# A change to a kernel

A Trainium2 kernel in raw Bass. Each change is traced through the code before it is run; then its result is given, and at the end why.

## The inputs

From the reference program:

~~~python
kernel_name = 'mk_gnn_resnorm_d2_gnn_r8_1f0eac'
~~~

The reference program's inputs, by name, type and shape:

~~~text
x: float32 [6250, 256]
src: int32 [206250]
dst: int32 [206250]
L0_gnn_Wq: float32 [256, 256]
L0_gnn_Wk: float32 [256, 256]
L0_gnn_Wv: float32 [256, 256]
L0_gnn_O_w: float32 [256, 256]
L0_gnn_O_b: float32 [256]
L0_gnn_ln1_w: float32 [256]
L0_gnn_ln1_b: float32 [256]
L0_gnn_f1_w: float32 [256, 512]
L0_gnn_f1_b: float32 [512]
L0_gnn_f2_w: float32 [512, 256]
L0_gnn_f2_b: float32 [256]
L0_gnn_ln2_w: float32 [256]
L0_gnn_ln2_b: float32 [256]
L0_gnn_gru_w_ih: float32 [256, 768]
L0_gnn_gru_w_hh: float32 [256, 768]
L0_gnn_gru_b_ih: float32 [768]
L0_gnn_gru_b_hh: float32 [768]
L1_gnn_W: float32 [256, 256]
L1_gnn_a: float32 [512]
~~~

## The kernel

This version passes the check below. Parts that the changes do not touch are left out, as marked.

~~~python
from contextlib import ExitStack, contextmanager
import numpy as np
import concourse.bass as bass
from concourse import mybir
F32 = mybir.dt.float32
F32R = mybir.dt.float32r
BF16 = mybir.dt.bfloat16
F16 = mybir.dt.float16
I32 = mybir.dt.int32
ALU = mybir.AluOpType
ACT = mybir.ActivationFunctionType
AX = mybir.AxisListType
P = 128
N_NODES = 6250
N_EDGES = 206250
D = 256
# ... lines 17 to 21 left out
TILES = -(-N_NODES // P)
GROUP = 7
GROUPS = TILES // GROUP
HALF = GROUP * P // 2
ROWS = TILES * P
# ... lines 27 to 31 left out
HT = D + 2
EPS = 1e-5
SCORE_SCALE = float(D_HEAD) ** -0.5
# ... lines 35 to 40 stand in the diff
def upto(g, n):
    return GROUP * g + n + 1
def tile_rows(g, n):
    return bass.ds(g * (GROUP * P) + n * P, P)
class Kit:
    def __init__(self, nc, ctx, whole=None):
        self.nc, self.ctx, self.sems = nc, ctx, []
        self.whole = whole or self
    def sb(self, name, shape, dt=F32):
        return self.ctx.enter_context(self.nc.sbuf_tensor(name, shape, dt))
    def ps(self, name, shape, dt=F32):
        return self.ctx.enter_context(self.nc.psum_tensor(name, shape, dt))
    def sem(self, name):
        self.sems.append(self.ctx.enter_context(self.nc.semaphore(name)))
        return self.sems[-1]
    def pool_dma_sem(self, name):
        return self.whole.sem(name)
    @contextmanager
    def stage(self, last=False):
        with ExitStack() as ctx:
            kit = Kit(self.nc, ctx, self.whole)
            yield kit
            if last:
                return
            with self.nc.Block() as block:
                @block.gpsimd
                def _(pool):
                    numbers = sorted(sem.num for sem in kit.sems)
                    first = numbers[0]
                    for n, following in zip(numbers, numbers[1:] + [None]):
                        if following != n + 1:
                            pool.sem_clear(range(first, n + 1))
                            first = following
def lasting(nc, kit):
    c = {"ident": kit.sb("ident", [P, P]), "half": kit.sb("minus_half", [P, 1]), "flag": kit.sb("edges_irregular", [1, 1], I32),
         "st": kit.sb("s_and_t", [P, TILES, 2])}
# ... lines 77 to 88 left out
class UpdateWeights:
    FIRST_WORDS = KC * D + 4 * D + 4 * KC + KC * D_FFN + FC
    def __init__(self, nc, kit, tmp, w):
        def sb(name, shape):
            return tmp.enter_context(nc.sbuf_tensor(name, shape, F32))
        self.w = w
        self.wo, self.rows, self.norms = sb("wo", [P, KC, D]), sb("rows", [P, 4, D]), sb("norms", [P, 2, 2, KC])
# ... lines 96 to 103 left out
    def load_first(self, nc, sp):
        sp.dma_start(self.wo[:], split_rows(self.w["O_w"])).then_inc(self.first_in, 16)
        for j, name in enumerate(("O_b", "ln1_w", "ln1_b", "f2_b")):
            sp.dma_start(self.rows[:, j, :], self.w[name].partition_broadcast(P)).then_inc(self.first_in, 16)
# ... lines 108 to 113 left out
    def load_rest(self, nc, sp):
        for name, dst in (("f2_w", self.f2[:]), ("gru_w_hh", self.whh), ("L1_W", self.w1[:, :, 0:D]),
                          ("gru_w_ih", self.gru[:, :, 0:3 * D])):
            sp.dma_start(dst, split_rows(self.w[name])).then_inc(self.rest_in, 16)
        sp.dma_start(self.a, self.w["L1_a"].partition_broadcast(P)).then_inc(self.rest_in, 16)
        for name, dst in (("gru_b_ih", self.bih), ("gru_b_hh", self.bhh)):
            with nc.allow_non_contiguous_dma("a few hundred bias values, once"):
                sp.dma_start(dst[:], self.w[name].rearrange("(m p) -> p m", p=P)).then_inc(self.rest_in, 16)
    def fold(self, nc, dve):
# ... lines 123 to 125 left out
        nc.vector.tensor_tensor(g[:, :, 0:2 * D], g[:, :, 0:2 * D], self.whh[:, :, 0:2 * D], ALU.add).then_inc(self.folded, 1)
        nc.vector.tensor_tensor(self.brz[:], self.bih[:, 0:4], self.bhh[:, 0:4], ALU.add).then_inc(self.folded, 1)
        n = 3
        for k in range(KC):
            for j in range(2):
                nc.vector.tensor_tensor(self.junk, self.w1[:, k, 0:D], self.a[:, j * D:(j + 1) * D], ALU.mult).then_inc(self.folded, 1)
                n += 1
                dve.wait_ge(self.folded, n)
                nc.vector.tensor_reduce(self.w1[:, k, D + j:D + j + 1], self.junk, AX.X, ALU.add).then_inc(self.folded, 1)
# ... lines 135 to 139 left out
def tile_steps(eng, step, delay):
    for T in range(PASS):
        step(T, T % QUAD)
    with eng.Fori(1, LAST_TILE // PASS) as i:
        for u in range(PASS):
# ... lines 145 to 151 stand in the diff
        def ps(name, shape):
            return tmp.enter_context(nc.psum_tensor(name, shape, F32))
# ... lines 154 to 161 stand in the diff
        prod = sb("qk_products", [P, N_HEADS, N_HEADS, D_HEAD])
        av = sb("av_products", [P, 2, N_HEADS, N_HEADS, D_HEAD])
# ... lines 164 to 170 stand in the diff
        qkv_in_psum, k_ready, v_ready = kit.sem("qkv_in_psum"), kit.sem("k_ready"), kit.sem("v_ready")
        products, reduced, maxed = kit.sem("qk_products_done"), kit.sem("scores_reduced"), kit.sem("scores_maxed")
        shifted, exped = kit.sem("scores_shifted"), kit.sem("scores_exped")
        summed, inverted, probs = kit.sem("probs_summed"), kit.sem("probs_inverted"), kit.sem("probs_ready")
        av_ready, x1_ready = kit.sem("av_products_ready"), kit.sem("x1_ready")
        x1_summed, weighted = kit.sem("x1_summed"), kit.sem("values_weighted")
        LEFT = N_HEADS - 2
# ... lines 178 to 183 stand in the diff
            if not isinstance(t, int) or t >= slots:
                eng.wait_ge(sem, t + 1 - slots)
        def part(k, t):
# ... lines 187 to 192 stand in the diff
                def step(T, u):
                    if is_tile(T):
                        free(sp, xT_in_psum, T, QUAD)
                        sp.dma_start(xt[:, u, :], x[rows(T), :]).then_inc(x_loaded[u], 16)
                    if isinstance(T, int) and T == 0:
                        for j, name in enumerate(("Wq", "Wk", "Wv")):
                            sp.dma_start(wqkv[:, :, j * D:(j + 1) * D], split_rows(w[name])).then_inc(w_loaded, 16)
                    if isinstance(T, int) and T == QUAD - 1:
                        lines["load_next"](sp)
                lines["load_dst"](sp)
                tile_steps(sp, step, 0)
                lines["first_ends"](sp)
            @block.tensor
            def _(pe):
                def step(T, u):
                    if isinstance(T, int) and T == 3:
                        lines["count_lines"](pe)
                    if isinstance(T, int) and T == 4:
                        lines["next_lines"](pe)
                    t, s = T - 6, u % 2
                    if is_tile(t):
                        if isinstance(T, int) and t == 0:
                            pe.wait_ge(minus_ready, 1)
                        pe.wait_ge(high, T - 5)
                        nc.tensor.matmul(x1_sum[:, s:s + 1, 0:D], minus[:], part(0, t), start=False, stop=True,
                                         skip_group_check=True).then_inc(less_high, 1)
                    if is_tile(T):
                        pe.wait_ge(x_loaded[u], 16 * (T // QUAD) + 16 if isinstance(T, int) else (T - u) * (16 // QUAD) + 16)
                        free(pe, v_ready, T, 2)
                        for k in range(KC):
                            last = nc.tensor.transpose(tpv[:, u % 2, k * P:(k + 1) * P], xt[:, u, k * P:(k + 1) * P],
                                                       c["ident"][:])
                        last.then_inc(xT_in_psum, 1)
                    t, s = T - 1, (u - 1) % 2
                    if is_tile(t):
# ... lines 228 to 234 left out
                        for k in range(KC):
                            last = nc.tensor.matmul(tpv[:, s, D:2 * D], xT[:, s, k * P:(k + 1) * P], wqkv[:, k, 2 * D:3 * D],
                                                    start=(k == 0), stop=(k == KC - 1))
                        last.then_inc(qkv_in_psum, 1)
                    t, s = T - 4, u % 2
                    if is_tile(t):
                        pe.wait_ge(av_ready, T - 3)
                        free(pe, low, t, 2)
                        for g in range(LEFT):
                            last = nc.tensor.matmul(x1_sum[:, s, 0:D], c["ident"][:], av[:, s, g].rearrange("p h d -> p (h d)"),
                                                    start=(g == 0), stop=(g == LEFT - 1))
                        last.then_inc(x1_summed, 1)
                tile_steps(pe, step, 6)
                lines["sum_bad"](pe)
            @block.scalar
            def _(act):
                def step(T, u):
# ... lines 252 to 258 stand in the diff
                        nc.scalar.copy(xT[:, u % 2, :], tpv[:, u % 2, 0:D]).then_inc(xT_ready, 1)
                    t, q = T - 1, (u - 1) % QUAD
                    if is_tile(t):
                        act.wait_ge(qkv_in_psum, T)
                        free(act, products, t, 2)
                        nc.scalar.copy(keys[:, q % 2, :], pqk[:, q % 2, D:2 * D]).then_inc(k_ready, 1)
                    if is_tile(T - 2):
                        act.wait_ge(shifted, T - 1)
                        q = (u - 2) % QUAD
                        nc.scalar.activation(sc[:, q], sc[:, q], ACT.Exp, scale=SCORE_SCALE).then_inc(exped, 1)
# ... lines 269 to 274 stand in the diff
                        act.wait_ge(x1_summed, T - 4)
                        if not isinstance(T, int):
                            act.wait_ge(x1_stored[q], (T - u) * (16 // QUAD) - (16 if u >= 1 else 32))
# ... lines 278 to 284 stand in the diff
                for n in range(QUAD):
                    act.wait_ge(x1_stored[n], 16 * len(range(n, TILES, QUAD)))
            @block.gpsimd
            def _(pool):
                def step(T, u):
                    if isinstance(T, int) and T == 3:
                        lines["first_gather"](pool)
                    t, q = T - 2, (u - 2) % QUAD
                    if is_tile(t):
                        pool.wait_ge(inverted, T - 1)
                        nc.gpsimd.tensor_tensor(sc[:, q], sc[:, q], rs[:, q % 2].unsqueeze(2).broadcast_to([P, N_HEADS, N_HEADS]),
                                                ALU.mult).then_inc(probs, 1)
# ... lines 297 to 302 left out
                        nc.gpsimd.tensor_tensor(av[:, q % 2], p_b, v_b, ALU.mult).then_inc(weighted, 1)
                        pool.wait_ge(weighted, T - 1)
                        nc.gpsimd.tensor_tensor(av[:, q % 2, 0:2], av[:, q % 2, 0:2], av[:, q % 2, LEFT:N_HEADS],
                                                ALU.add).then_inc(av_ready, 1)
# ... lines 307 to 309 left out
            def _(dve):
                def step(T, u):
                    a, qa, b, qb = T - 1, (u - 1) % QUAD, T - 2, (u - 2) % QUAD
                    if is_tile(a):
# ... lines 314 to 319 left out
                        nc.vector.tensor_tensor(prod[:], q_b, k_b, ALU.mult).then_inc(products, 1)
                    if isinstance(T, int) and T == 2:
                        lines["first_lines"](dve)
                    if isinstance(T, int) and T == 3:
                        lines["spans"](dve)
                    if is_tile(b):
                        dve.wait_ge(exped, T - 1)
                        free(dve, probs, b, 2)
                        nc.vector.tensor_reduce(sm[:, qb % 2], sc[:, qb], AX.X, ALU.add).then_inc(summed, 1)
                    if is_tile(a):
                        dve.wait_ge(products, T)
                        free(dve, shifted, a, 2)
                        nc.vector.tensor_reduce(raw[:, qa % 2, 0:N_HEADS * N_HEADS].rearrange("p (h g) -> p h g", h=N_HEADS), prod[:],
                                                AX.X, ALU.add).then_inc(reduced, 1)
# ... lines 334 to 336 left out
                    if is_tile(a):
                        dve.wait_ge(reduced, T)
                        free(dve, shifted, a, 2)
                        scores = raw[:, qa % 2, 0:N_HEADS * N_HEADS].rearrange("p (h g) -> p h g", h=N_HEADS)
                        nc.vector.tensor_reduce(mx[:, qa % 2], scores, AX.X, ALU.max).then_inc(maxed, 1)
                    if is_tile(a):
                        dve.wait_ge(maxed, T)
                        free(dve, av_ready, a, QUAD)
# ... lines 345 to 354 stand in the diff
    with eng.Fori(0, (GROUPS - 1) // 2) as i:
        for k in range(2):
            body(2 * i + 1 + k)
def hold(eng, sem, value, least=1):
    if isinstance(value, int):
# ... lines 360 to 364 left out
def group_rows(g):
    return bass.ds(g * (GROUP * P), GROUP * P)
def order(steps):
    out = []
    for step in steps.split():
        name, at = step.split(":")
        shift = 1 if at.endswith("+1") else -1 if at.endswith("-1") else 0
        out.append((name, int(at[:-2] if shift else at), shift))
# ... lines 373 to 404 left out
TURN_AT, SUM_AT, HALF_AT = ({s: i for i, s in enumerate(steps)} for steps in (TURNS, SUMS, HALVES))
def update_rows(nc, kit, c, w, x, x1, agg, xmid_out, table_out, over, st_kept, flagged, norm_sems, prefetch):
    with ExitStack() as tmp:
        def sb(name, shape, dt=F32):
            return tmp.enter_context(nc.sbuf_tensor(name, shape, dt))
        def ps(name, shape):
            return tmp.enter_context(nc.psum_tensor(name, shape, F32))
# ... lines 412 to 423 left out
        x1t, agt = (sb(f"u_{s}", [P, GROUP, D]) for s in ("x1", "agg"))
# ... lines 425 to 483 left out
        def tensor(pe):
            pe.wait_ge(over, 1)
            def turn(g, what, n, src):
# ... lines 487 to 490 left out
                for k in range(KC):
                    last = nc.tensor.transpose(tp[:, use % 2, k * P:(k + 1) * P], src[:, n, k * P:(k + 1) * P], c["ident"][:])
                last.then_inc(turned[what], 1)
            def rows_matmul(g, what, n, lhsT, rhs, chunks, cols, summed):
# ... lines 495 to 499 left out
                for k in range(chunks):
                    last = nc.tensor.matmul(mo[:, use % 2, 0:cols], lhsT[:, k, n * P:(n + 1) * P], rhs[:, k, :], start=(k == 0),
                                            stop=(k == chunks - 1))
                last.then_inc(summed, 1)
            def half_matmul(g, what, n, w, col, src, half, summed):
# ... lines 505 to 513 left out
                for k in range(KC):
                    last = nc.tensor.matmul(hf[:, use % 4, 0:HALF], w[:, k, col:col + P],
# ... lines 516 to 518 left out
            for g, what, n in in_order(UPDATE_TENSOR):
# ... lines 520 to 551 left out
                elif what == "gru":
# ... lines 553 to 556 left out
                    for k in range(KC):
                        last = nc.tensor.transpose(tp[:, use % 2, k * P:(k + 1) * P], nT[:, k, n * P:(n + 1) * P], c["ident"][:])
# ... lines 559 to 567 left out
            nc.tensor.matmul(tp[0:1, 0, 0:P], ends[:, 2:3], c["ident"][:], start=True, stop=True).then_inc(st_turned, 1)
        def scalar(act):
# ... lines 570 to 574 left out
            def scaled(g, what, n, dst, norm):
                act.wait_ge(turned[what], upto(g, n))
                for k in range(KC):
                    last = nc.scalar.activation(dst[:, k, n * P:(n + 1) * P], tp[:, TURN_AT[g, what, n] % 2, k * P:(k + 1) * P],
                                                ACT.Identity, bias=weights.norms[:, norm, 1, k:k + 1],
                                                scale=weights.norms[:, norm, 0, k:k + 1])
# ... lines 581 to 754 left out
class EdgeWalk:
    def __init__(self, kit, tmp, nc, name, weighted, bank, like=None):
        def sb(what, shape, dt=F32):
            return tmp.enter_context(nc.sbuf_tensor(f"{name}_{what}", shape, dt))
# ... lines 759 to 762 left out
        self.rows, self.old, self.recv = sb("rows", [P, self.cols]), sb("old", [P, self.cols]), sb("recv", [P, HT])
# ... lines 764 to 767 left out
        self.to_f, self.to = sb("to_f", [P, 1]), sb("to", [P, 1], I32)
        self.sums = bank
# ... lines 770 to 853 left out
        nc.gpsimd.indirect_dma_start(out, bass.IndirectOffsetOnAxis(ap=k.to[:, 0:1], axis=0), k.old[:], None) \
# ... lines 855 to 904 left out
WINDOW = 2
WPT = P // WINDOW
CHUNKS = -(-ROWS // (2 * WINDOW * P)) * 2
LAST_CHUNK = CHUNKS * P
REACH = SLOTS * P
# ... lines 910 to 912 left out
LINES = EPP // EROW
# ... lines 914 to 918 left out
def compare(nc, out, numbers, values, op):
    pairs = out.rearrange("p q (c b) -> p q c b", b=2)
    shape = list(pairs.shape)
    return nc.vector.tensor_tensor(pairs, numbers.rearrange("p (c b) -> p c b", b=2).unsqueeze(1).broadcast_to(shape),
                                   paired(values, shape[2]), op)
class ChunkEnds:
    def __init__(self, memory, whole):
# ... lines 926 to 928 left out
        self.high = memory.sb("e_high", [P, REACH], I32)
        self.rel, self.square = memory.sb("e_rel", [P, REACH]), memory.sb("e_rel_squared", [P, REACH])
        self.found, self.ends = memory.sb("e_found", [P, 2, REACH], F16), memory.sb("edge_ends", [P, 2, P], F16)
        self.fetched = whole.pool_dma_sem("e_fetched")
    def gather(self, nc, pairs, idx):
        nc.gpsimd.indirect_dma_start(self.pair[:].rearrange("p e x -> p (e x)"), None, pairs,
                                     bass.IndirectOffsetOnAxis(ap=idx, axis=0)).then_inc(self.fetched, 16)
    def split_high(self, nc, split):
        nc.vector.tensor_scalar(self.high[:], self.pair[:, :, 0], 7, None, ALU.logical_shift_right).then_inc(split, 1)
    def split_low(self, nc, split):
        nc.vector.scalar_tensor_tensor(out=self.found[:, 0], in0=self.high[:], scalar=-float(P), in1=self.pair[:, :, 0],
                                       op0=ALU.mult, op1=ALU.add).then_inc(split, 1)
    def place(self, nc, middle, split):
        nc.vector.tensor_scalar(self.rel[:], self.pair[:, :, 1], middle, None, ALU.add).then_inc(split, 1)
    def square_place(self, nc, split):
        nc.vector.tensor_tensor(self.square[:], self.rel[:], self.rel[:], ALU.mult).then_inc(split, 1)
    def key(self, nc, split):
        nc.vector.scalar_tensor_tensor(out=self.rel[:], in0=self.high[:], scalar=float(WINDOW), in1=self.rel[:],
                                       op0=ALU.mult, op1=ALU.add).then_inc(split, 1)
    def own_keys(self, nc, split):
        nc.vector.scalar_tensor_tensor(out=self.found[:, 1], in0=self.square[:], scalar=WINDOW * WINDOW / 4, in1=self.rel[:],
                                       op0=ALU.is_lt, op1=ALU.mult).then_inc(split, 1)
    def store(self, sp, found, stored):
# ... lines 952 to 972 stand in the diff
    same_ready, compared, fewer_ready = kit.sem("e_same_ready"), kit.sem("e_compared"), kit.sem("e_fewer_ready")
    counted, line0_ready, idx_ready = kit.sem("e_counted"), kit.sem("e_line0_ready"), kit.sem("e_idx_ready")
# ... lines 975 to 980 stand in the diff
    def load_next(sp):
        sp.dma_start(d1[:], dst[1:EDGES + 1].rearrange("(p e) -> p e", p=P)).then_inc(d1_in, 16)
    def first_ends(sp):
        sp.wait_ge(split, 6)
        chunk.store(sp, found, found_stored)
        sp.wait_ge(found_stored, 16)
        chunk.load(sp, found, ends_loaded)
        sp.wait_ge(ends_loaded, 16)
    def constants(pool):
        nc.gpsimd.iota(numbers[:], [[1, P]], base=0, channel_multiplier=0,
                       allow_small_or_imprecise_dtypes=True).then_inc(consts, 1)
        nc.gpsimd.iota(first_node[:], [[WINDOW * P, CHUNKS]], base=0, channel_multiplier=WINDOW,
# ... lines 993 to 1005 left out
    def search(dve):
        dve.wait_ge(consts, 8)
        nc.vector.tensor_scalar(chunk.middle[:], first_node[:], -1.0, -(WINDOW - 1) / 2, ALU.mult, ALU.add).then_inc(sets, 1)
# ... lines 1009 to 1019 left out
        compare(nc, fewer[:], numbers[:, 0:CHUNKS], above[:], ALU.is_gt).then_inc(fewer_ready, 1)
        for a, b in pieces:
            compare(nc, less[:, a:b], numbers[:], within[:, a:b], ALU.is_gt).then_inc(compared, 1)
    def first_lines(dve):
        dve.wait_ge(counted, 1)
        nc.vector.tensor_scalar(line0[:], pc, 1.0, 0.0, ALU.subtract, ALU.max).then_inc(line0_ready, 1)
        dve.wait_ge(line0_ready, 1)
        nc.vector.tensor_scalar(chunk.idx[:], line0[:], float(EDGES // EROW - RPW), None, ALU.min).then_inc(idx_ready, 1)
    def spans(dve):
        dve.wait_ge(nexts_ready, 1)
        n = CHUNKS - 1
        nc.vector.scalar_tensor_tensor(out=late[:, 0:n], in0=line0[:, 0:n], scalar=-1.0, in1=pn, op0=ALU.mult,
                                       op1=ALU.add).then_inc(bad_ready, 1)
    def first_chunk(dve):
        dve.wait_ge(chunk.fetched, 16)
        chunk.split_high(nc, split)
        chunk.place(nc, chunk.middle[:, 0:1], split)
        dve.wait_ge(split, 2)
        chunk.split_low(nc, split)
        chunk.square_place(nc, split)
        dve.wait_ge(split, 4)
        chunk.key(nc, split)
        dve.wait_ge(split, 5)
        chunk.own_keys(nc, split)
    def judge(dve):
        n = CHUNKS - 1
        dve.wait_ge(d1_in, 16)
# ... lines 1047 to 1059 stand in the diff
        dve.wait_ge(verdict_ready, 1)
        nc.vector.tensor_copy(c["flag"][:], verdict[:])
    def count_lines(pe):
# ... lines 1063 to 1067 left out
        for n, (a, b) in enumerate(pieces):
            pe.wait_ge(compared, n + 1)
            for l in range(a, b):
                last = nc.tensor.matmul(pc, less[:, l, :], same[:, l, :], start=False, stop=(l == LINES - 1))
        last.then_inc(counted, 1)
    def next_lines(pe):
        pe.wait_ge(line0_ready, 1)
        nc.tensor.matmul(pn, next_one[:], line0[:, 0:CHUNKS - 1], start=True, stop=False)
        nc.tensor.matmul(pn, wrap[:], line0[:, 1:CHUNKS], start=False, stop=True).then_inc(nexts_ready, 1)
# ... lines 1077 to 1083 stand in the diff
BATCHES = WPT // BATCH
STRIDE = 128
EACH = TILES // BATCHES
assert BATCHES * BATCH == WPT and EACH * BATCHES < TILES and KEYS <= STRIDE
def count_and_sum(nc, kit, c, x1_parts, dst, src, x1, agg, counts, pairs, found, chunk, over, prefetch):
    with ExitStack() as tmp:
        def sb(name, shape, dt=F32):
# ... lines 1091 to 1099 stand in the diff
        walk = EdgeWalk(kit, tmp, nc, "l0", False, pagg[:, 0, :])
        picked, split = kit.sem("b_chunk_picked"), kit.sem("b_chunk_split")
        found_stored, ends_loaded = kit.sem("b_found_stored"), kit.sem("b_ends_loaded")
# ... lines 1103 to 1105 left out
        summed, half_kept = kit.sem("b_summed"), kit.sem("b_half_kept")
        sums_ready = [kit.sem(f"b_sums_ready{k}") for k in range(2)]
# ... lines 1108 to 1117 left out
        def next_chunk(s, k, build):
            return build and k == 0 and not (isinstance(s, int) and s == TILES - 1)
        def chunk_of(s, i):
            return 0 if isinstance(s, int) and s == 0 else i + 1
        def older(s, k, i):
            return None if isinstance(s, int) and s < 2 else (bass.ds((s - 2) * P, P), i - k)
        def sync(sp):
            flag = sp.value_load(c["flag"][0:1, 0:1], min_val=0, max_val=1)
            with sp.If(flag == 0):
                def step(s, k, i, build, use):
                    if use:
                        o = 1 - k
                        rows = bass.ds((s - 1) * P, P)
                        sp.wait_ge(kept, BATCHES * s)
                        sp.dma_start(counts[rows, :], c16[:, o].rearrange("p t w -> p (t w)")).then_inc(c16_stored[o], 16)
                    if older(s, k, i):
                        rows, n = older(s, k, i)
                        sp.wait_ge(sums_ready[k], n + 1)
                        sp.dma_start(agg[rows, :], sums[:, k, :]).then_inc(sums_stored[k], 16)
# ... lines 1137 to 1160 left out
        def gpsimd(pool):
            flag = pool.value_load(c["flag"][0:1, 0:1], min_val=0, max_val=1)
            with pool.If(flag == 0):
# ... lines 1164 to 1167 left out
                def step(s, k, i, build, use):
                    if build:
# ... lines 1170 to 1173 left out
                        for j in range(2):
                            last = nc.gpsimd.tensor_copy(ends[:, k, j], chunk.ends[:, j, k * WPT:(k + 1) * WPT].unsqueeze(2)
                                                         .broadcast_to([P, WPT, 2]))
                        last.then_inc(ends_ready, 1)
                    if next_chunk(s, k, build):
# ... lines 1179 to 1181 left out
                        nc.gpsimd.tensor_copy(chunk.idx_now[:], chunk.idx[:, bass.ds(t + 1, 1)]).then_inc(picked, 1)
                        nc.gpsimd.tensor_copy(chunk.middle_now[:], chunk.middle[:, bass.ds(t + 1, 1)]).then_inc(picked, 1)
                        hold(pool, picked, 2 * t + 2)
                        chunk.gather(nc, pairs, chunk.idx_now[:, 0:1])
                steps(pool, step)
            with pool.Else():
                edge_walk_pool(nc, pool, walk, x1, agg)
# ... lines 1189 to 1191 left out
        def vector(dve):
            flag = dve.value_load(c["flag"][0:1, 0:1], min_val=0, max_val=1)
            with dve.If(flag == 0):
                dve.wait_ge(consts, 2)
                nc.vector.tensor_scalar(keys[:], keys[:], (WINDOW - 1) / 2, None, ALU.subtract).then_inc(consts, 1)
# ... lines 1197 to 1204 stand in the diff
                        dve.wait_ge(picked, 2 * t + 2)
                        chunk.split_high(nc, split)
                        chunk.place(nc, chunk.middle_now[:, 0:1], split)
                    elif b == 4:
                        dve.wait_ge(split, SPLITS * t + 2)
                        if not isinstance(t, int) or t >= 1:
                            dve.wait_ge(found_stored, 16 * t)
                        chunk.split_low(nc, split)
                    elif b == 5:
                        chunk.square_place(nc, split)
                    elif b == 6:
                        dve.wait_ge(split, SPLITS * t + 4)
                        chunk.key(nc, split)
                    elif b == 7:
                        dve.wait_ge(split, SPLITS * t + 5)
                        chunk.own_keys(nc, split)
# ... lines 1221 to 1237 left out
                dve.wait_ge(sums_ready[0], (TILES + 1) // 2)
# ... lines 1239 to 1241 left out
        def tensor(pe):
            flag = pe.value_load(c["flag"][0:1, 0:1], min_val=0, max_val=1)
            with pe.If(flag == 0):
                def step(s, k, i, build, use):
                    o = 1 - k
                    def use_source_tile(hi):
# ... lines 1248 to 1254 stand in the diff
                    for b in range(BATCHES):
                        if build:
                            pe.wait_ge(hot, BATCHES * s + b + 1)
# ... lines 1258 to 1263 left out
                        if use and b % 2 == 1:
                            for hi in range(EACH * (b - 1), EACH * (b + 1)):
                                use_source_tile(hi)
                    if use:
                        for hi in range(EACH * BATCHES, TILES):
                            use_source_tile(hi)
# ... lines 1270 to 1272 left out
        def scalar(act):
            flag = act.value_load(c["flag"][0:1, 0:1], min_val=0, max_val=1)
            with act.If(flag == 0):
                def step(s, k, i, build, use):
                    o = 1 - k
                    for b in range(BATCHES if build else 0):
                        act.wait_ge(built, BATCHES * s + b + 1)
                        if b == 0 and use:
                            act.wait_ge(summed, s - 1)
# ... lines 1282 to 1293 stand in the diff
        return {"sync": sync, "tensor": tensor, "scalar": scalar, "gpsimd": gpsimd, "vector": vector, "walk": walk}
def weigh_and_sum(nc, kit, c, src, dst, table, counts, sums, xmid, out, st_kept, flagged, norm_sems, first_walk, prefetch):
    cols = GROUP * P
    slots = 4
    with ExitStack() as tmp:
        def sb(name, shape, dt=F32):
            return tmp.enter_context(nc.sbuf_tensor(name, shape, dt))
        high, low = sb("d_rows_high", [P, TILES, HT], F32R), sb("d_rows_low", [P, TILES, HT], F32R)
# ... lines 1302 to 1307 left out
        acc = tmp.enter_context(nc.psum_tensor("d_acc", [P, GROUP + 1, 512], F32))
        walk = EdgeWalk(kit, tmp, nc, "l1", True, acc[:, 0, :], like=first_walk)
        sb("d_beyond_update", [P, P])
        xm, y = sb("d_xmid", [P, GROUP, HT]), sb("d_y", [P, GROUP, HT])
        cnt = sb("d_counts", [P, GROUP, cols], F16)
# ... lines 1313 to 1365 left out
        def sync(sp):
# ... lines 1367 to 1395 left out
            with sp.Else():
                edge_walk_sync(nc, sp, walk, src, dst, sums)
                sp.wait_ge(walk.s_stored, 16 * EDGE_TILES)
                def rows(J):
# ... lines 1400 to 1503 left out
        def keep_spread(act, q):
            act.wait_ge(spread, q + 1)
            at = spread_cols(q)
            nc.scalar.activation(s_exp[:, at], acc[:, GROUP, 0:at.stop - at.start], ACT.Exp,
                                 scale=-(1.0 - ALPHA)).then_inc(s_ready, 1)
        def scalar(act):
# ... lines 1510 to 1516 left out
            with act.If(flag == 0):
                def round_rows(m):
                    act.wait_ge(one_set, m // GROUP + 1)
                    act.wait_ge(exp_t, 2)
                    nc.scalar.activation(high[:, m, :], staged[m // GROUP % 2][:, m % GROUP, :], ACT.Copy,
                                         scale=t_scale[:, m:m + 1]).then_inc(high_ready, 1)
# ... lines 1523 to 1566 left out
        def spread_sources(pe, q):
            if q >= 1:
                pe.wait_ge(s_ready, q)
            for t in range(q * per, min(TILES, (q + 1) * per)):
                col = t % per * P
                last = nc.tensor.matmul(acc[:, GROUP, col:col + P], c["st"][:, t, 0:1].broadcast_to([P, P]), c["ident"][:],
                                        start=True, stop=True)
            last.then_inc(spread, 1)
        def tensor(pe):
# ... lines 1576 to 1579 left out
            with pe.If(flag == 0):
# ... lines 1581 to 1585 left out
                def body(J, together=TOGETHER):
                    for t in range(together):
# ... lines 1588 to 1591 left out
                        for r in range(GROUP):
                            if t == 0 and (not isinstance(J, int) or J >= 1):
                                pe.wait_ge(kept, J * GROUP + r + 1 - GROUP)
                            last = products(t, r)
                        last.then_inc(used, 1)
                    pe.wait_ge(low_ready, TILES)
                    pe.wait_ge(split, J * TILES + TILES)
                    for r in range(GROUP):
                        for t in range(together, TILES):
                            last = products(t, r)
                            if r == GROUP - 1:
                                last.then_inc(used, 1)
                        if r < GROUP - 1:
                            last.then_inc(done, 1)
# ... lines 1606 to 1616 left out
def build(nc, a, out):
    w = {n: a["L0_gnn_" + n] for n in _WEIGHTS}
    w["L1_W"], w["L1_a"] = a["L1_gnn_W"], a["L1_gnn_a"]
    def scratch(name, shape):
        return nc.dram_tensor(name, shape, F32, kind="Internal").ap()
    x1, xmid = scratch("x1_table", [ROWS, D]), scratch("xmid", [ROWS, D])
    table = scratch("node_table", [ROWS, HT])
    agg, sums = scratch("agg", [ROWS + P, D]), scratch("sums", [ROWS + P, HT])
    counts = nc.dram_tensor("edge_counts", [ROWS, ROWS], F16, kind="Internal").ap()
    found = nc.dram_tensor("edges_found", [P, 2 * REACH], F16, kind="Internal").ap()
    with ExitStack() as ctx:
        kit = Kit(nc, ctx)
        c = lasting(nc, kit)
        with ExitStack() as held:
# ... lines 1631 to 1645 stand in the diff
                prefetch = {}
                counting = count_and_sum(nc, k, c, parts, a["dst"], a["src"], x1, agg, counts, a["pairs"], found, chunk, over, prefetch)
                held.close()
                updating = update_rows(nc, k, c, w, a["x"], x1, agg, xmid, table, over, st_kept, flagged, norm_sems, prefetch)
                weighing = weigh_and_sum(nc, k, c, a["src"], a["dst"], table, counts, sums, xmid, out, st_kept, flagged, norm_sems,
# ... lines 1651 to 1698 left out
~~~

## The check

Each version is built for the chip and then run in the instruction-level simulator with its race detector on. The run must end, and the outputs must be finite and agree with the reference within bounds. A version can fail by a data race, a semaphore race, a deadlock, NaN or inf, wrong values, a read of memory that it has not written, or a refusal by the build. The simulator fills memory that was never written with NaN and refuses most reads of bytes that still belong to an earlier tile.

## Change 1, to the kernel above

~~~diff
--- before.py
+++ after.py
@@ -35,6 +35,9 @@
 ALPHA = 0.2
 TINY = 1.2e-38
 SPAN = 40.0
+X1_SCALE = 256.0
+LOW_SCALE = 2048.0
+V_LIMIT = 128.0
 assert TILES == GROUPS * GROUP and GROUPS % 2 == 1
 def before(g, n, slots):
     return GROUP * g + max(0, n - slots + 1)
@@ -145,7 +148,7 @@
             step(PASS * i + u, u % QUAD)
     for T in range(LAST_TILE, TILES + delay):
         step(T, T % QUAD)
-def attention_rows(nc, kit, c, w, x, x1_out, dst, pairs, found, chunk, early, parts_after):
+def attention_rows(nc, kit, c, w, x, x1_out, dst, pairs, found, chunk, parts):
     with ExitStack() as tmp:
         def sb(name, shape, dt=F32):
             return tmp.enter_context(nc.sbuf_tensor(name, shape, dt))
@@ -154,8 +157,8 @@
         tpv, pqk = ps("q_tp_and_v", [P, 2, 512]), ps("p_qk", [P, 2, 512])
         raw = ps("p_scores", [P, 2, 512])
         x1_sum = ps("p_x1", [P, 2, 512])
-        lines = find_lines(nc, kit, Kit(nc, tmp, kit.whole), early, c, chunk, dst, pairs, found, x1_sum, raw, parts_after)
-        parts = lines["parts"]
+        v_squares = sb("v_squares", [P, TILES])
+        lines = find_lines(nc, kit, Kit(nc, tmp, kit.whole), c, chunk, dst, pairs, found, x1_sum, raw, v_squares)
         wqkv = sb("wqkv", [P, KC, 3 * D])
         xt, xT = sb("qx", [P, QUAD, D]), sb("qxT", [P, 2, D])
         keys, v = sb("k_rows", [P, 2, D]), sb("v", [P, QUAD, D])
@@ -164,7 +167,8 @@
         sc = sb("scores", [P, QUAD, N_HEADS, N_HEADS])
         mx, sm, rs = (sb(s, [P, 2, N_HEADS]) for s in ("score_max", "prob_sum", "prob_rsum"))
         x1 = sb("x1_tile", [P, QUAD, D])
-        minus = sb("minus_ident", [P, P], F32R)
+        minus = sb("minus_ident", [P, P], F16)
+        v_junk = sb("v_squared", [P, D])
         w_loaded = kit.sem("wqkv_loaded")
         x_loaded = [kit.sem(f"q_x_loaded{n}") for n in range(QUAD)]
         xT_in_psum, xT_ready = kit.sem("q_xT_in_psum"), kit.sem("q_xT_ready")
@@ -178,6 +182,7 @@
         x1_stored = [kit.sem(f"x1_stored{n}") for n in range(QUAD)]
         high, low = kit.sem("x1_high"), kit.sem("x1_low")
         minus_ready, less_high = kit.sem("minus_ident_ready"), kit.sem("x1_less_high")
+        v_judged = kit.sem("v_squares_summed")
         def is_tile(t):
             return not isinstance(t, int) or 0 <= t < TILES
         def free(eng, sem, t, slots):
@@ -187,6 +192,8 @@
             return parts[:, t:t + 1, k, :] if isinstance(t, int) else parts[:, bass.ds(t, 1), k, :]
         def rows(t):
             return bass.ds(t * P, P)
+        def square_of(t):
+            return v_squares[:, t:t + 1] if isinstance(t, int) else v_squares[:, bass.ds(t, 1)]
         with nc.Block() as block:
             @block.sync
             def _(sp):
@@ -252,7 +259,8 @@
                     t, s = T - 6, u % 2
                     if is_tile(t):
                         act.wait_ge(less_high, T - 5)
-                        nc.scalar.copy(part(1, t), x1_sum[:, s:s + 1, 0:D]).then_inc(low, 1)
+                        nc.scalar.activation(part(1, t), x1_sum[:, s:s + 1, 0:D], ACT.Copy,
+                                             scale=X1_SCALE * LOW_SCALE).then_inc(low, 1)
                     if is_tile(T):
                         act.wait_ge(xT_in_psum, T + 1)
                         free(act, qkv_in_psum, T, 2)
@@ -269,6 +277,9 @@
                     t, q = T - 1, (u - 1) % QUAD
                     if is_tile(t):
                         free(act, av_ready, t, QUAD)
+                        act.wait_ge(v_judged, T - 1)
+                        nc.scalar.activation(v_junk[:], tpv[:, q % 2, D:2 * D], ACT.Square,
+                                             accum_out=square_of(t)).then_inc(v_judged, 1)
                         nc.scalar.copy(v[:, q, :], tpv[:, q % 2, D:2 * D]).then_inc(v_ready, 1)
                     t, q = T - 5, (u - 1) % QUAD
                     if is_tile(t):
@@ -278,7 +289,8 @@
                         elif t >= QUAD:
                             act.wait_ge(x1_stored[q], 16 * (t // QUAD))
                         nc.scalar.copy(x1[:, q, :], x1_sum[:, q % 2, 0:D]).then_inc(x1_ready, 1)
-                        nc.scalar.copy(part(0, t), x1_sum[:, q % 2:q % 2 + 1, 0:D]).then_inc(high, 1)
+                        nc.scalar.activation(part(0, t), x1_sum[:, q % 2:q % 2 + 1, 0:D], ACT.Copy,
+                                             scale=X1_SCALE).then_inc(high, 1)
                         act.wait_ge(x1_ready, T - 4)
                         act.dma_start(x1_out[rows(t), :], x1[:, q, :]).then_inc(x1_stored[q], 16)
                 tile_steps(act, step, 6)
@@ -345,10 +357,11 @@
                         nc.vector.tensor_tensor(sc[:, qa], raw[:, qa % 2, 0:N_HEADS * N_HEADS].rearrange("p (h g) -> p h g", h=N_HEADS),
                                                 mx[:, qa % 2].unsqueeze(2).broadcast_to([P, N_HEADS, N_HEADS]),
                                                 ALU.subtract).then_inc(shifted, 1)
-                nc.vector.tensor_scalar(minus[:], c["ident"][:], -1.0, None, ALU.mult).then_inc(minus_ready, 1)
+                nc.vector.tensor_scalar(minus[:], c["ident"][:], -1.0 / X1_SCALE, None, ALU.mult).then_inc(minus_ready, 1)
                 lines["search"](dve)
                 tile_steps(dve, step, 2)
                 lines["first_chunk"](dve)
+                dve.wait_ge(v_judged, TILES)
                 lines["judge"](dve)
 def group_steps(eng, body):
     body(0)
@@ -952,21 +965,21 @@
         sp.dma_start(found, self.found[:].rearrange("p j e -> p (j e)")).then_inc(stored, 16)
     def load(self, sp, found, loaded):
         sp.dma_start_transpose(self.ends[:], found).then_inc(loaded, 16)
-def find_lines(nc, kit, held, tmp, c, chunk, dst, pairs, found, bank, last_bank, parts_after):
+def find_lines(nc, kit, held, c, chunk, dst, pairs, found, bank, last_bank, v_squares):
     def sb(name, shape, dt=F32):
-        return tmp.enter_context(nc.sbuf_tensor(name, shape, dt))
+        return held.sb(name, shape, dt)
     above_i, within_i = sb("e_above_i", [P, LINES], I32), sb("e_within_i", [P, LINES], I32)
     above, within = sb("e_above", [P, LINES, 2], F16), sb("e_within", [P, LINES, 2], F16)
     numbers = sb("e_numbers", [P, P], F16)
     same, fewer = sb("e_same", [P, LINES, CHUNKS], BF16), sb("e_fewer", [P, LINES, CHUNKS], BF16)
     less, onesb = sb("e_less", [P, LINES, P], BF16), sb("e_ones_bf", [P, P], BF16)
-    parts = parts_after()
     d0, d1 = held.sb("e_dst", [P, EPP], I32), held.sb("e_dst_next", [P, EPP], I32)
     falls, fall = held.sb("e_falls", [P, EPP], BF16), held.sb("e_fall", [P, 1])
     line0, first_node = held.sb("e_line0", [P, CHUNKS]), held.sb("e_first_node", [P, CHUNKS])
     real, late = held.sb("e_real", [P, CHUNKS]), held.sb("e_late", [P, CHUNKS])
     next_one, wrap = held.sb("e_next_one", [P, P]), held.sb("e_wrap", [P, P])
     ones, bad, verdict = held.sb("e_ones", [P, 1]), held.sb("e_bad", [P, 2]), held.sb("e_verdict", [1, 1])
+    v_largest = held.sb("e_v_largest", [P, 1])
     pc, pn, pf = bank[:, 0, 0:CHUNKS], bank[:, 1, 0:CHUNKS - 1], last_bank[0:1, 0, 0:1]
     d0_in, d1_in, consts = kit.sem("e_dst_loaded"), kit.sem("e_dst_next_loaded"), kit.sem("e_consts")
     lines_split, halves, sets = kit.sem("e_lines_split"), kit.sem("e_lines_paired"), kit.sem("e_limits_set")
@@ -975,6 +988,7 @@
     split, found_stored, ends_loaded = kit.sem("e_split"), kit.sem("e_found_stored"), kit.sem("e_ends_loaded")
     falls_ready, bad_ready, bad_summed = kit.sem("e_falls_ready"), kit.sem("e_bad_ready"), kit.sem("e_bad_summed")
     nexts_ready, verdict_ready = kit.sem("e_next_lines"), kit.sem("e_verdict_ready")
+    v_range = kit.sem("e_v_range")
     pieces = [(a, min(a + LINES_AT_ONCE, LINES)) for a in range(0, LINES, LINES_AT_ONCE)]
     def load_dst(sp):
         sp.dma_start(d0[:], dst[0:EDGES].rearrange("(p e) -> p e", p=P)).then_inc(d0_in, 16)
@@ -1047,13 +1061,18 @@
         nc.vector.tensor_tensor(falls[:], d0[:], d1[:], ALU.is_gt).then_inc(falls_ready, 1)
         dve.wait_ge(falls_ready, 1)
         nc.vector.tensor_reduce(fall[:], falls[:], AX.X, ALU.add).then_inc(falls_ready, 1)
+        nc.vector.tensor_reduce(v_largest[:], v_squares[:], AX.X, ALU.max).then_inc(v_range, 1)
+        dve.wait_ge(v_range, 1)
+        dve.wait_ge(falls_ready, 2)
+        nc.vector.scalar_tensor_tensor(out=fall[:], in0=v_largest[:], scalar=V_LIMIT * V_LIMIT, in1=fall[:], op0=ALU.is_gt,
+                                       op1=ALU.add).then_inc(falls_ready, 1)
         dve.wait_ge(bad_ready, 1)
         nc.vector.scalar_tensor_tensor(out=late[:, 0:n], in0=late[:, 0:n], scalar=float(RPW - 1), in1=real[:, 0:n],
                                        op0=ALU.is_gt, op1=ALU.mult).then_inc(bad_ready, 1)
         dve.wait_ge(bad_ready, 2)
         nc.vector.tensor_reduce(bad[:, 0:1], late[:, 0:n], AX.X, ALU.add).then_inc(bad_ready, 1)
         dve.wait_ge(bad_ready, 3)
-        dve.wait_ge(falls_ready, 2)
+        dve.wait_ge(falls_ready, 3)
         nc.vector.tensor_tensor(bad[:, 1:2], bad[:, 0:1], fall[:], ALU.add).then_inc(bad_ready, 1)
         dve.wait_ge(bad_summed, 1)
         nc.vector.tensor_scalar(verdict[:], pf, 1.0, None, ALU.min).then_inc(verdict_ready, 1)
@@ -1077,7 +1096,7 @@
     def sum_bad(pe):
         pe.wait_ge(bad_ready, 4)
         nc.tensor.matmul(pf, bad[:, 1:2], ones[:], start=True, stop=True).then_inc(bad_summed, 1)
-    return {"parts": parts, "load_dst": load_dst, "load_next": load_next, "first_ends": first_ends, "constants": constants,
+    return {"load_dst": load_dst, "load_next": load_next, "first_ends": first_ends, "constants": constants,
             "first_gather": first_gather, "search": search, "first_lines": first_lines, "first_chunk": first_chunk,
             "spans": spans, "judge": judge, "count_lines": count_lines, "next_lines": next_lines, "sum_bad": sum_bad}
 BATCH = 8
@@ -1091,9 +1110,9 @@
             return tmp.enter_context(nc.sbuf_tensor(name, shape, dt))
         nodes, keys = sb("b_nodes", [P, P], F16), sb("b_keys", [P, KEYS], F16)
         ends = sb("b_ends", [P, 2, 2, WPT, 2], F16)
-        ca = sb("b_counts", [P, 2, TILES, P], F32R)
         lo1, key1 = sb("b_lo_hot", [P, 2, BATCH, P], BF16), sb("b_key_hot", [P, 2, BATCH, KEYS], BF16)
-        c16 = sb("b_counts_16", [P, 2, TILES, P], F16)
+        sb("b_over_update", [P, 4 * TILES, P])
+        c16 = sb("b_counts", [P, 2, TILES, P], F16)
         sums = sb("b_sums", [P, 2, D])
         pcnt = tmp.enter_context(nc.psum_tensor("b_pcounts", [P, 2, BATCH, STRIDE], F32))
         pagg = tmp.enter_context(nc.psum_tensor("b_pagg", [P, 2, 512], F32))
@@ -1197,8 +1216,8 @@
                 dve.wait_ge(consts, 3)
                 def add_halves(o, copied):
                     dve.wait_ge(half_kept, copied)
-                    nc.vector.tensor_tensor(sums[:, o, :], pagg[:, o, D:2 * D], sums[:, o, :], ALU.add) \
-                        .then_inc(sums_ready[o], 1)
+                    nc.vector.scalar_tensor_tensor(out=sums[:, o, :], in0=pagg[:, o, D:2 * D], scalar=1.0 / (X1_SCALE * LOW_SCALE),
+                                                   in1=sums[:, o, :], op0=ALU.mult, op1=ALU.add).then_inc(sums_ready[o], 1)
                 def next_ends(t, b):
                     if b == 3:
                         dve.wait_ge(chunk.fetched, 16 * t + 32)
@@ -1248,7 +1267,7 @@
                         if hi == 0:
                             pe.wait_ge(kept, BATCHES * s)
                             pe.wait_ge(sums_ready[o], i)
-                        last = nc.tensor.matmul(pagg[:, o, :], ca[:, o, hi, :], x1_parts[:, hi].rearrange("p m d -> p (m d)"),
+                        last = nc.tensor.matmul(pagg[:, o, :], c16[:, o, hi, :], x1_parts[:, hi].rearrange("p m d -> p (m d)"),
                                                 start=(hi == 0), stop=(hi == TILES - 1))
                         if hi == TILES - 1:
                             last.then_inc(summed, 1)
@@ -1282,12 +1301,11 @@
                             act.wait_ge(c16_stored[k], 16 * (i + 1 - k))
                         counted = pcnt[:, b % 2, :, 0:KEYS].rearrange("p j (t w) -> p t j w", w=WINDOW)
                         rows = slice(b * BATCH * WINDOW, (b + 1) * BATCH * WINDOW)
-                        nc.scalar.copy(ca[:, k, :, rows].rearrange("p t (j w) -> p t j w", w=WINDOW), counted)
                         nc.scalar.copy(c16[:, k, :, rows].rearrange("p t (j w) -> p t j w", w=WINDOW), counted).then_inc(kept, 1)
                     if use:
                         act.wait_ge(summed, s)
                         act.wait_ge(sums_stored[o], 16 * i)
-                        nc.scalar.copy(sums[:, o, :], pagg[:, o, 0:D]).then_inc(half_kept, 1)
+                        nc.scalar.activation(sums[:, o, :], pagg[:, o, 0:D], ACT.Copy, scale=1.0 / X1_SCALE).then_inc(half_kept, 1)
                 steps(act, step)
             with act.Else():
                 edge_walk_scalar(nc, act, walk)
@@ -1631,15 +1649,9 @@
             memory = Kit(nc, held, kit)
             memory.sb("first_weights_home", [P, UpdateWeights.FIRST_WORDS])
             chunk = ChunkEnds(memory, kit)
-            with kit.stage() as k, ExitStack() as early:
-                early.enter_context(nc.sbuf_tensor("x1_parts_of_first_tiles", [P, 10, 2, D], F32))
-                kept_parts = []
-                def parts_after():
-                    early.close()
-                    kept_parts.append(memory.sb("x1_parts", [P, TILES, 2, D], F32R))
-                    return kept_parts[0]
-                attention_rows(nc, k, c, w, a["x"], x1, a["dst"], a["pairs"], found, chunk, early, parts_after)
-            parts = kept_parts[0]
+            parts = memory.sb("x1_parts", [P, TILES, 2, D], F16)
+            with kit.stage() as k:
+                attention_rows(nc, k, c, w, a["x"], x1, a["dst"], a["pairs"], found, chunk, parts)
             with kit.stage(last=True) as k:
                 over, st_kept, flagged = k.sem("counting_over"), k.sem("s_and_t_kept"), k.sem("d_flag_set")
                 norm_sems = {s: k.sem(f"rows_{s}") for s in ("stats", "mean", "var", "rstd")}
~~~

### Trace

1. Inventory, in diff order.
 - Constants X1_SCALE = 256, LOW_SCALE = 2048, V_LIMIT = 128.
 - `attention_rows` takes `parts`. `v_squares` [P,49] is added. `find_lines` temporaries move into the attention stack.
 - `minus` becomes F16. `v_junk` [P,256], semaphore `v_judged` and helper `square_of` are added.
 - ACT: low part scaled by 524288, a new Square with `accum_out`, high part scaled by 256.
 - DVE: `minus` = -ident/256, and a wait on `v_judged` before `judge`.
 - `find_lines`: `v_largest`, `v_range`, a third `falls_ready` count.
 - Counting: `ca` removed, filler `b_over_update` added, `c16` feeds the matmul, and the two result halves are rescaled.
 - `build`: `x1_parts` becomes F16 and is allocated before the attention stage.

2. Arithmetic of the split. High is fp16(256·x1). The matmul adds `minus` = -2^-8, exact in fp16, times high, so PSUM holds x1 - high/256. Low is that residual times 2^19. Can either overflow? The score probabilities sum to one, so |x1| is bounded by the largest |v|. The guard keeps a row's sum of squares at or below 16384, so |v| ≤ 128 and 256·128 = 32768, below 65504. The half-step of fp16 just under 32768 is 8, and 8·2048 = 16384, also finite. Exactly at 32768 it is at most 16, giving 32768. About 22 bits survive, enough to stand in for the former pair. Both matmul operands are F16, output is fp32 PSUM.

3. Undoing the scale. pagg columns 0:D hold counts·high and D:2D hold counts·low. ACT writes `scale=1.0 / X1_SCALE` of the first; DVE adds the second times `1.0 / (X1_SCALE * LOW_SCALE)`. That restores x1 sums. The DVE instruction has one PSUM input (`pagg`) and one SBUF input (`sums`), within the Trainium skill's PSUM page, which allows at most one PSUM tensor input. `dve.wait_ge(half_kept, copied)` keeps the ACT read of the bank away from it. Small integer counts were already put into F16 `c16`, and are exact there.

4. The new Square. It reads `tpv[:, q % 2, D:2 * D]` for t = T-1. In the same step ACT has waited `qkv_in_psum` ≥ T, which is tile t's third projection. First trip T=1: `v_judged` ≥ 0, writes column 0, count becomes 1. T=2 waits for 1, so `v_junk` is not written over while in flight. Middle T=20 waits 19 and 19 tiles have been counted. Last T=49 waits 48 and brings 49. The wait on its own previous increment cannot block.

5. May PE overwrite the bank while Square still reads? PE at tile T needs `free(pe, v_ready, T, 2)`: T=2 waits `v_ready` ≥ 1. That increment sits on the ACT copy following Square. The Trainium skill's TensorE page calls ACT strict FIFO. The copy cannot finish ahead of the read issued before it on that queue. The same dependence exists for `x1`, whose copy is followed by the one that increments `high`, after which PE rewrites `x1_sum`. In the same step PE's transpose has already filled the other slot: T%2 against (T-1)%2, different banks. No DVE line shown reads `tpv`. Closed by that `v_ready` wait.

6. `v_squares` to DVE. Columns 0..48 are each written once, static or through `bass.ds(t, 1)`. `dve.wait_ge(v_judged, TILES)` waits for all 49 before `tensor_reduce` over [P,49]. Its output is guarded by `v_range` ≥ 1, and `fall` by `falls_ready` ≥ 2. The in-place scalar_tensor_tensor raises it to 3, and the reader of `fall` now waits 3. ACT's last tiles do not need anything DVE issues after `tile_steps`, so there is no cycle. PE `sum_bad` still waits `bad_ready` ≥ 4: the increments are spans, late, reduce and sum, unchanged.

7. If the guard fires, `flag` is 1 and the counting stage takes the edge walk with fp32 `x1`. This is a correct path rather than a wrong value; which path the inputs give cannot be read, but either computes the sums.

8. Removed early overlay. Before, `find_lines` temporaries lay in `early`, closed before `x1_parts` of 49·2·256·4 = 100352 bytes was allocated over them. Now `x1_parts` takes 50176 and the temporaries stand separately. This removes an aliasing hazard. Does it fit? The change is -50176, plus temporaries, plus 1024 + 196 + 4, less 256. CHUNKS = 26, so each line costs 256 (`less`) + 104 (`same`, `fewer`) + 16 = 376 bytes. `numbers` and `onesb` add 512. The stage grows only if LINES exceeds about 129. EPP and EROW are left out. With about 1612 edges per partition and 16 per line, LINES is near 101 and the temporaries are near 38.5K, a net decrease. With 8 per line there would be growth near 27K, so space stays a residual risk.

9. Counting-stage addresses. Before: parts 100352 + `ca` 2·49·128·4 = 50176, with `c16` after `lo1` and `key1`. Sum 150528. Now: parts 50176 + filler 4·49·128·4 = 100352. Sum 150528 again. So `c16`, `sums` and the walk keep their addresses, and the peak is identical. `lo1` and `key1` move down by 100352, and `nodes`, `keys`, `ends` by 50176. Could the update stage write there early? The moved buffers occupy bytes formerly inside `x1_parts`, which PE reads until the final sum, so anything safe over that was already held back; the moved buffers are last used while building tile 48, before its sum. The update's PE begins with `pe.wait_ge(over, 1)`. The signalling of `over` and the prefetch are left out. `first_weights_home` stays below in `held`.

10. Reuse of `c16` by PE. Step s builds slot k, last read by PE summing tile s-2 in step s-1. ACT at b=0 runs `act.wait_ge(summed, s - 1)`, which is that sum; s=2 waits 1. The store's reader is covered by `c16_stored[k]`. PE at hi=0 waits `kept` ≥ BATCHES·s, all eight batches of tile s-1 written by the remaining copy, which carries the increment. The deleted `ca` copy had no increment of its own, so no count changes. Last s=49 waits `kept` ≥ 392 = 49·8.

11. `minus` readiness: PE waits `minus_ready` at t=0 before its first matmul. ACT's low copy waits `less_high`. `part(0)` and `part(1)` are both written for every tile before the stage ends, so the counting reads find them written under the same tensor.

12. Weighing. No order fault, count mismatch or scale mismatch appears. The riskiest access is the Square's read of `tpv`, closed by `free(pe, v_ready, T, 2)` behind the FIFO copy; the other risk is SBUF space in the attention stage, likely smaller than before. Forecast: the version passes.

Verdict before the run: it passes the check (chance of passing: 85 in 100).

### Result

The version passed the check.

## Why change 1 passed

A near version failed with a data race:

~~~text
RaceCondition: Single-core race (core 0)
WRITE(u_h1T) without proper synchronization with prior op READ(b_sums) that updates b_sums_stored0 to 400, but this WRITE only waited on b_sums_stored0 >= 384. The prior op is SDMA packets on HWDGE queue of SP (qSPDynamicHW) engines 0,1,2,3,4,5,6,7,8,9,10,11,12,13,14,15 (#215 on engine 0).
Prior Instruction I-2095 :  SP DMACopy wait:S[b_sums_ready0]>=25 out=[dt.float32@agg_set+1572864:[[256, 128], [1, 256]]] in=[dt.float32@b_sums_set:[[512, 128], [1, 256]]] queue=qSPDynamicHW mode=Copy oob_is_err=True cce_op=AluOpType.bypass single_packet=False ant_dge_precooked=True  update:S[b_sums_stored0]+=16
[cut]
~~~

From that version to this one:

~~~diff
--- before.py
+++ after.py
@@ -1112,4 +1112,5 @@
         ends = sb("b_ends", [P, 2, 2, WPT, 2], F16)
         lo1, key1 = sb("b_lo_hot", [P, 2, BATCH, P], BF16), sb("b_key_hot", [P, 2, BATCH, KEYS], BF16)
+        sb("b_over_update", [P, 4 * TILES, P])
         c16 = sb("b_counts", [P, 2, TILES, P], F16)
         sums = sb("b_sums", [P, 2, D])
~~~

The change could most easily have broken at the handover from counting to the update stage. `x1_parts` becomes F16 and falls from 100352 to 50176 bytes per partition, and `ca` (50176) disappears. Without compensation everything from `c16` up slides down by 100352 bytes. `sb("b_over_update", [P, 4 * TILES, P])` adds 4·49·128·4 = 100352, so `c16`, `b_sums` and the walk keep their old addresses, 150528 bytes of parts plus `ca` or filler as before.

The near version differs only by that line. There the update's `u_h1T` lands on `b_sums`. The prior read is SP's store to `agg_set+1572864`; 1572864 = 48·128·256, so it stores tile 48, the last. It raises `b_sums_stored0` to 400 = 25·16, while the writer had waited only for 384 = 24·16. The writer's engine is not printed. ACT is likely, because its last `act.wait_ge(sums_stored[o], 16 * i)` has i = 24, which is 384.

The message gives the rule for this pair: the new writer of the reused bytes must be synchronized with the old DMA reader's completion, here `b_sums_stored0` at 400. The filler removes the overlap for this pair rather than adding the wait. In the kernel before the change the same distance came from the F32R `x1_parts` and `ca`.

The trace in hindsight. The forecast was right. Step 9 decided it: "Sum 150528 again. So `c16`, `sums` and the walk keep their addresses". It did not say what the filler protects, the last SP store from `b_sums` against early update writes, and step 12 named the Square's read of `tpv` as the riskiest access instead. The sums in steps 8 and 9 recount correctly. Step 8 guessed the edges per line, and the build that passed settles its space doubt. Step 9 rested on left-out signalling of `over` and prefetch lines for the moved `lo1` and `key1`; the pass shows no race there in the simulator, and says nothing of a chip.

To carry over. When a change shrinks or removes an SBUF buffer and a following stage reuses the space, recompute the addresses of every buffer above it, and check each new overlap against the old reader's completion, for a DMA its last completion count.
